# A change to a kernel

A Trainium2 kernel in raw Bass for eight cores. Each change is traced through the code before it is run; then its result is given, and at the end why.

## The inputs

From the reference program:

~~~python
kernel_name = 'mk_adaln_attn_ffn_d1_seqx_r4_9bdb05'
~~~

The reference program's inputs, by name, type and shape, before any split over the cores:

~~~text
x: float32 [4, 512, 512]
cond_2048: float32 [4, 512]
L0_cond_W_ih: float32 [512, 1536]
L0_cond_W_hh: float32 [512, 1536]
L0_cond_b_ih: float32 [1536]
L0_cond_b_hh: float32 [1536]
L0_attn_w_q_a: float32 [512, 384]
L0_attn_q_a_ln: float32 [384]
L0_attn_w_q_b: float32 [384, 3072]
L0_attn_w_kv_a: float32 [512, 192]
L0_attn_kv_a_ln: float32 [128]
L0_attn_w_kv_b: float32 [128, 4096]
L0_attn_w_out: float32 [2048, 512]
L0_cond2_rms_weight: float32 [512]
L0_cond2_Wk: float32 [512, 512]
L0_cond2_Wo: float32 [512, 512]
L0_cond2_ln_gamma: float32 [512]
L0_cond2_ln_beta: float32 [512]
L0_ffn_W_up: float32 [2048, 512]
L0_ffn_W_gate: float32 [2048, 512]
L0_ffn_W_down: float32 [512, 2048]
~~~

## The kernel

This version passes the check below. Parts that the changes do not touch are left out, as marked.

~~~python
from contextlib import ExitStack
import concourse.bass as bass
import numpy as np
from concourse import mybir
F32 = mybir.dt.float32
F16 = mybir.dt.float16
BF16 = mybir.dt.bfloat16
ACT = mybir.ActivationFunctionType
ALU = mybir.AluOpType
AX_X = mybir.AxisListType.X
NCORES = 8
P = 128
B, T, D = 4, 512, 512
HALVES = NCORES // B
C = D // P
NT = T // P
NH = 16
QL, KL = 384, 128
DN, DR, DV = 128, 64, 128
QC = QL // P
F = 2048
# ... lines 22 to 25 left out
QSCALE = float(1.0 / np.sqrt(DN + DR))
RMS_EPS = 1e-6
TERN_EPS = 1e-8
UP = 64.0
# ... lines 30 to 32 left out
GATES = 3
GC = GATES * C
TW = 512
NPIECE = 3 * C * F // TW
HALF_P = P // 2
WIDTHS = (P, HALF_P)
TILES = [(0, P)] + [(start, HALF_P) for start in range(P, T, HALF_P)]
UNITS = [(q, tuple(range(h, h + P // width))) for q, (_, width) in enumerate(TILES) for h in range(0, NH, P // width)]
NU = len(UNITS)
FIRST = [next(g for g, unit in enumerate(UNITS) if unit[0] == q) for q in range(len(TILES))]
FIRST_UNIT = {P: 13, HALF_P: 12}
LATENT = {P: dict(q=(1, 2, 3), kv=(4, 5), keep_q=3, keep_kv=5, squares=(4, 6), keys=7, sums=(7, 8), mean=8, diagonal=9,
                  spread=11, scale=11, parts=12, rows=13),
# ... lines 46 to 48 left out
PHASES = {P: dict(project_rope=1, project=1, copy_q=1, rotate=2, scores_latent=6, scores_rope=6, row_max=6, exponent=7,
                  normalise=7, turn_probs=9, copy_probs=9, values=11, copy_o=11, output=14),
          HALF_P: dict(project_rope=1, project=1, copy_q=1, rotate=1, scores_latent=4, scores_rope=5, row_max=5,
                       exponent=6, normalise=6, turn_probs=8, copy_probs=8, values=12, copy_o=12, output=15)}
SPLIT_PHASES = dict(low_q=2, low_probs=9)
SPLIT = len(TILES) - 2
# ... lines 55 to 63 stand in the diff
def flat(x):
    return x.rearrange("p a b -> p (a b)")
def rope_leads(g):
    return len(UNITS[g][1]) > 1 or UNITS[g][1][0] % 2 == 0
def ropes_until(g):
    return sum(rope_leads(i) for i in range(g + 1))
def background():
    parts = {}
    at = 0
    for g, (q, _) in enumerate(UNITS[:FIRST[-1]]):
# ... lines 74 to 77 left out
        phases = {**PHASES[pace], **(SPLIT_PHASES if before_last else AT_END[pace].get(FIRST[q + 1] - g, {}))}
# ... lines 79 to 87 left out
def key_chunks(q):
    end = sum(TILES[q])
    return [(k, min(P, end - k * P)) for k in range((end + P - 1) // P)]
def build(nc, a):
    tern_scratch = nc.dram_tensor("tern_scratch", [3, P, C * F], F16, kind="Internal").ap()
    with ExitStack() as ctx:
        def sem(name):
            return ctx.enter_context(nc.semaphore(name))
        def sb(stack, name, shape, dt=F32):
            return stack.enter_context(nc.sbuf_tensor(name, shape, dt))
        bank = [ctx.enter_context(nc.psum_tensor(f"bank{i}", [P, 512], F32)) for i in range(8)]
        ident = sb(ctx, "ident", [P, P])
# ... lines 100 to 102 left out
        x1_t = sb(ctx, "x1_t", [P, C, T])
# ... lines 104 to 110 left out
        ld_tern = [sem(f"ld_tern_{w}") for w in ("up", "gate", "down")]
        with ExitStack() as st:
            recurrence_and_attention(nc, a, tern_scratch, sem, lambda *r: sb(st, *r), bank, ident, ones, minus_half,
                                     x1_t, block_parts, w_scale, late, tern, ld_tern, mix_w, small, ld_small)
        with ExitStack() as st:
            mixing_and_expert(nc, a, sem, lambda *r: sb(st, *r), bank, ident, ones, minus_half, x1_t, block_parts, w_scale,
                              tern, ld_tern, mix_w, small, ld_small)
def recurrence_and_attention(nc, a, tern_scratch, sem, sb, bank, ident, ones, minus_half, x1_t, block_parts, w_scale, late,
# ... lines 119 to 127 stand in the diff
    wqk_mem = sb("wqk_mem", [P, NH * QL])
    wqk = wqk_mem[:].bitcast(F16).rearrange("p (h s n) -> p h s n", h=NH, s=2)
    w_raw = wqk_mem[:].rearrange("p (c n) -> p c n", c=C)
    wvo_mem = sb("wvo_mem", [P, NH * D])
    wvo = wvo_mem[:].bitcast(F16).rearrange("p (h s n) -> p h s n", h=NH, s=2)
    w_ih = wvo_mem[:, 0:3 * C * D].rearrange("p (c n) -> p c n", c=C)
    gate_in = late[:, 2 * half_cols:].rearrange("p (m t) -> p m t", m=GC)
# ... lines 135 to 142 left out
    fold_in = sb("fold_in", [P, 2, QL + KL + DV + D])
    fold_flat = flat(fold_in[:])
    prob, prob_t = (fold_flat[:, i * 2 * T:(i + 1) * 2 * T].rearrange("p (s n) -> p s n", s=2) for i in range(2))
# ... lines 146 to 159 left out
    w_qa = sb("w_qa", [P, 2, C, QL], F16)
    w_kva = sb("w_kva", [P, 2, C, 2 * P], F16)
    qa_raw = wvo_mem[:, 3 * C * D:3 * C * D + C * QL].rearrange("p (c n) -> p c n", c=C)
    kva_raw = wqk_mem[:, 12 * QL:12 * QL + C * 2 * P].rearrange("p (c n) -> p c n", c=C)
    rope = sb("rope", [P, T])
    rope_q = sb("rope_q", [P, 2, T])
    dup = sb("dup", [P, P])
    ident_bf = sb("ident_bf", [P, P], BF16)
    causal = sb("causal", [P, sum(WIDTHS)], BF16)
    ln_q = sb("ln_q", [P, QC])
    ln_kv = sb("ln_kv", [P, 1])
# ... lines 171 to 177 left out
    q_t = sb("q_t", [P, 2, P])
    q_rot = sb("q_rot", [P, 2, P])
    split_q = flat(q_t[:]).bitcast(F16).rearrange("p (i s n) -> p i s n", i=2, s=2)
    split_prob = flat(prob_t).bitcast(F16).rearrange("p (i s n) -> p i s n", i=2, s=2)
    split_kv = raw[:, 0].bitcast(F16).rearrange("p (s n) -> p s n", s=2)
    split_rows = raw[:, 1].bitcast(F16).rearrange("p (s k n) -> p s k n", s=2, k=NT)
    negmax = sb("negmax", [P, 2])
# ... lines 185 to 207 stand in the diff
    ld_mix, mix_high, mix_out = sem("ld_mix"), sem("mix_high"), sem("mix_out")
    blocks_summed, blocks_high = sem("blocks_summed"), sem("blocks_high")
# ... lines 210 to 214 left out
    keys_high, keys_low, q_low, probs_low = sem("keys_high"), sem("keys_low"), sem("q_low"), sem("probs_low")
# ... lines 216 to 220 left out
    h_done, h_low, h_put, h_kept = sem("h_done"), sem("h_low"), sem("h_put"), sem("h_kept")
# ... lines 222 to 228 left out
    tr_mm, pt_done, pv_mm, o_done, y_mm, x1_done = (sem("tr_mm"), sem("pt_done"), sem("pv_mm"), sem("o_done"),
                                                    sem("y_mm"), sem("x1_done"))
    GI_STEP = 2
# ... lines 232 to 238 stand in the diff
    LIMITS_SET = 3
    START = {start + width: q for q, (start, width) in enumerate(TILES[:-1])}
    def latent_at(t):
        for end, q in START.items():
            phases = LATENT[TILES[q][1]]
# ... lines 244 to 247 left out
    def vector_has_work(t):
        if any(name in ("low_q", "low_probs", "copy_o", "normalise", "row_max", "rotate", "add_attention", "sum_blocks")
               for name, _ in parts_at.get(t, ())):
            return True
        head, k = divmod(t - FOLD_STEP, FOLD_PACE)
        if 0 <= head < NH and (k != 1 or head % 2 == 0):
# ... lines 254 to 260 stand in the diff
        return sum(TERN_AT[2 * i + 2] < t for i in range(NPIECE))
    gi_cells = gate_in[:, 0:2 * C]
    turn_cells = turn[:].rearrange("p g k s -> p (g k) s")
# ... lines 264 to 271 stand in the diff
            sp.dma_start(x_t[:, :, 0:P], a["x_t"][:, :, 0:P]).then_inc(ld_x[0], 16)
            def load_whh(c):
                sp.dma_start(w_raw[:, c], a["w_hh"][:, c]).then_inc(ld_whh[c], 16)
            def load_wih(c):
# ... lines 276 to 305 stand in the diff
                        sp.wait_ge(mix_out, 4 * C)
                    if pair >= 2:
                        sp.wait_ge(rope_out, pair - 1)
                    sp.dma_start(w_rope_in[:, pair % 2], a["w_rope"][:, pair]).then_inc(ld_rope[pair % 2], 16)
            for name, dst in small.items():
                sp.dma_start(dst[:], a[name]).then_inc(ld_small, 16)
            sp.wait_ge(tern_stored, 16 * NPIECE)
            sp.wait_ge(r_and_s, 2 * T)
            sp.wait_ge(n_put, T)
            sp.wait_ge(rz_put, T)
            for w in range(3):
                sp.dma_start(tern[w], tern_scratch[w]).then_inc(ld_tern[w], 16)
        @block.tensor
# ... lines 319 to 324 stand in the diff
                    mm = pe.matmul((rope_bank, s_bank)[i % 2][:, 0:P], w_ih[:, c, m * P:m * P + P],
                                   x_t[:, c, tile * P:tile * P + P], start=(c == 0), stop=(c == C - 1))
                if part == 1:
                    mm.then_inc(gi_mm, 1)
            def fold_qk(head):
                pe.wait_ge(ld_fold[head % 2], head // 2 * 16 + 16)
                if head == 0:
                    pe.wait_ge(gi_first, 2)
                else:
                    pe.wait_ge(qk_out, head)
                for m in range(QC):
                    mm = pe.matmul(q_bank[:, m * P:m * P + P], fold_in[:, head % 2, m * P:m * P + P],
# ... lines 337 to 342 stand in the diff
                    pe.wait_ge(vo_out, head)
                cols = slice(half * D // 2, half * D // 2 + D // 2)
                mm = pe.matmul(rope_bank[:, cols], fold_in[:, head % 2, QL + KL:QL + KL + DV],
                               fold_in[:, head % 2, QL + KL + DV:][:, cols], start=True, stop=True)
# ... lines 347 to 430 left out
            def value_rows(q):
# ... lines 432 to 437 left out
                first, end = start // P * P, start + width
                pe.transpose(turn_bank[0:end - first, 0:P], kv_t[:, first:end], ident[:]).then_inc(kvr_mm, 1)
            def project_rope(g):
                q, heads = UNITS[g]
                width = TILES[q][1]
                if g == FIRST[q]:
                    pe.wait_ge(krot_done, q + 1)
                    pe.wait_ge(qlat_parts, q + 1)
                    if q == 0:
                        pe.wait_ge(rope_out, NH // 2)
                else:
                    pe.wait_ge(rot_done, g)
                for i in range(max(len(heads) // 2, 1)):
                    for m in range(QC):
                        for n, (w, part) in enumerate(PRODUCTS):
                            mm = pe.matmul(rope_bank[:, i * width:i * width + width],
                                           w_rope[:, heads[0] // 2 + i, w, m * P:m * P + P], q_parts[:, part, m, 0:width],
                                           start=(m == 0 and n == 0), stop=(m == QC - 1 and n == 2))
                mm.then_inc(rope_mm, 1)
# ... lines 457 to 470 stand in the diff
            def scores_latent(g):
                q, _ = UNITS[g]
                start, width = TILES[q]
                end = start + width
                if q >= SPLIT:
                    pe.wait_ge(q_low, g - SPLIT_UNIT + 1)
                    if g == FIRST[q]:
                        pe.wait_ge(keys_low, 2 * (q - SPLIT) + 3)
# ... lines 479 to 491 left out
            def scores_rope(g):
                q, _ = UNITS[g]
                start, width = TILES[q]
                end, mask = start + width, sum(w for w in WIDTHS if w > width)
# ... lines 496 to 500 left out
            def turn_probs(g):
                q, _ = UNITS[g]
                pe.wait_ge(norm_done, g + 1)
                if g == FIRST[q]:
                    if q >= SPLIT:
                        pe.wait_ge(keys_low, 2 * (q - SPLIT) + 4)
                    else:
                        pe.wait_ge(kvr_done, q + 1)
                if g == NU - 1:
                    pe.wait_ge(exp_done, g)
                elif g > SPLIT_UNIT:
                    pe.wait_ge(probs_low, g - SPLIT_UNIT)
                elif g > 0:
                    pe.wait_ge(pt_done, g)
                for k, rows in key_chunks(q):
                    tr = pe.transpose(turned_bank(g)[0:rows, k * P:k * P + P], prob[:, g % 2, k * P:k * P + rows], ident[:])
                tr.then_inc(tr_mm, 1)
            def values(g):
                q, _ = UNITS[g]
                if q >= SPLIT:
                    pe.wait_ge(probs_low, g - SPLIT_UNIT + 1)
                else:
                    pe.wait_ge(pt_done, g + 1)
                if g == FIRST[q]:
                    pe.wait_ge(lat_done, 4 * q + 4)
                else:
                    pe.wait_ge(o_done, g)
# ... lines 528 to 533 stand in the diff
                                           stop=(k == len(chunks) - 1 and n == 2))
                    mm.then_inc(pv_mm, 1)
                    return
                for k, rows in chunks:
                    mm = pe.matmul(o_bank[:, 0:P], kv_rows[0:rows, k, :], prob_t[0:rows, g % 2, k * P:k * P + P],
                                   start=(k == 0), stop=(k == len(chunks) - 1))
                mm.then_inc(pv_mm, 1)
            def output(g):
                q, heads = UNITS[g]
                width = TILES[q][1]
                pe.wait_ge(o_done, g + 1)
                if g == FIRST[q] and q > 0:
                    pe.wait_ge(x1_done, q)
                for i, head in enumerate(heads):
                    for c in range(C):
                        for n, (w, part) in enumerate(PRODUCTS):
                            mm = pe.matmul(y_bank[:, c * width:c * width + width], wvo[:, head, w, c * P:c * P + P],
                                           o_parts[:, g % 2, part, i * width:i * width + width],
                                           start=(head == 0 and c == 0 and n == 0),
                                           stop=(head == NH - 1 and c == C - 1 and n == 2), skip_group_check=True)
                mm.then_inc(y_mm, 1)
# ... lines 555 to 601 left out
            busy = set(range(GI_STEP, GI_STEP + N_GI))
            busy.update(FOLD_STEP + FOLD_PACE * head + k for head in range(NH) for k in range(3))
            for at, parts in parts_at.items():
# ... lines 605 to 624 stand in the diff
                between(t)
                if t not in busy:
                    if t > 0:
                        pe.wait_ge(turned, 3 * t)
                    stay_warm(rz_bank[0:1, 2 * P:4 * P], w_high[:, 0, 0:2 * P], WARM)
                step(t)
            last = len(TILES) - 1
# ... lines 632 to 673 stand in the diff
        def _(act):
            def split_high(c):
                act.wait_ge(ld_whh[c], 16)
                act.activation(w_high[:, c], w_raw[:, c], ACT.Copy).then_inc(w_split[0], 1)
            def split_low(c):
                act.wait_ge(w_split[1], c + 1)
                act.activation(w_low[:, c], w_raw[:, c], ACT.Copy, scale=LOW).then_inc(w_split[2], 1)
            def keep_gate_input(i):
                tile, m = divmod(i, GC)
                act.wait_ge(gi_mm, GATES + i - GC + 1)
                act.activation(gate_in[:, m, tile * P:tile * P + P], (rope_bank, s_bank)[i % 2][:, 0:P], ACT.Identity,
                               scale=UP * (2 if m >= 2 * C else 1), bias=in_bias[:, m:m + 1]).then_inc(gi_kept, 1)
            def step(t):
# ... lines 687 to 691 left out
                act.activation(h_arg[:, :, 1:4:2], n_sum[:, :, 5].unsqueeze(2).to_broadcast([P, C, 2]), ACT.Tanh,
                               scale=0.5 / UP).then_inc(n_gate, 1)
                if t + 1 < T:
                    put_rz(t + 1)
            def keep_state(t):
                act.wait_ge(h_done, 2 * t + 3)
                if t + 1 < T:
                    act.activation(h_arg[:, :, 0:3:2], h_full[:, :, 4].unsqueeze(2).to_broadcast([P, C, 2]), ACT.Copy,
                                   scale=1.0 / UP).then_inc(h_put, 1)
                    put_n(t + 1)
                act.wait_ge(h_low, t + 2)
# ... lines 703 to 708 stand in the diff
            def abs_sums(i):
                act.wait_ge(ld_raw[i % 2], i // 2 * 16 + 16)
                act.activation(abs_out[:], raw[:, i % 2], ACT.Abs,
                               accum_out=abs_part[:, i // (NPIECE // 3), i % (NPIECE // 3):i % (NPIECE // 3) + 1]
# ... lines 713 to 719 stand in the diff
                    act.activation(w_kva[:, 0, c], kva_raw[:, c], ACT.Copy, scale=UP).then_inc(lat_w_high, 1)
            def squares(q, i):
# ... lines 722 to 732 left out
            def keep_value_rows(q):
                rows = key_chunks(q)[-1][1]
                act.wait_ge(kvr_mm, q + 1)
                if q > 0:
                    act.wait_ge(pv_mm, FIRST[q])
# ... lines 738 to 743 left out
            def copy_q(g):
                act.wait_ge(proj_mm, g + 1)
# ... lines 746 to 752 stand in the diff
                act.wait_ge(max_done, g + 1)
                if g >= 2:
# ... lines 755 to 757 left out
            def keys_before(i):
                act.wait_ge(tern_done, 2 * NPIECE)
                act.wait_ge((lat_done, kvr_done)[i], (4 * SPLIT, SPLIT)[i])
                if i == 0:
                    act.activation(split_kv[:, 0, 0:SPLIT_KEYS], kv_t[:, 0:SPLIT_KEYS], ACT.Copy).then_inc(keys_high, 1)
# ... lines 763 to 773 left out
            def output_high(g):
                act.wait_ge(pv_mm, g + 1)
                if g >= 2:
                    act.wait_ge(y_mm, g - 1)
                act.activation(o_parts[:, g % 2, 0], o_bank[:, 0:P], ACT.Copy).then_inc(o_high, 1)
            def copy_probs(g):
                chunks = key_chunks(UNITS[g][0])
                act.wait_ge(tr_mm, g + 1)
                if g >= 2:
                    act.wait_ge(pv_mm, g - 1)
# ... lines 784 to 789 stand in the diff
                    k, rows = part
                    cp = act.activation(out[0:rows, k * P:k * P + P], turn_bank[0:rows, k * P:k * P + P], ACT.Copy)
                cp.then_inc(pt_done, 1)
            def between(t):
# ... lines 794 to 796 left out
                if 0 <= head < NH:
                    if k == 0:
                        act.wait_ge(qk_mm, head + 1)
# ... lines 800 to 852 left out
            for m in range(C):
                kept = act.activation(gate_in[:, m, 0:P], q_bank[:, m * P:m * P + P], ACT.Identity, scale=UP,
# ... lines 855 to 864 left out
            last = len(TILES) - 1
# ... lines 866 to 868 left out
            keep_keys(last)
            query_high(last)
            new_keys(last)
# ... lines 872 to 886 stand in the diff
            act.wait_ge(blocks_summed, NBLK)
            act.activation(block_parts[:, 0], block_t[:], ACT.Copy).then_inc(blocks_high, 1)
        @block.vector
        def _(dve):
# ... lines 891 to 901 stand in the diff
                    dve.tensor_reduce(pre[:, i], turn_sums[i], AX_X, ALU.add).then_inc(signal, 1)
                dve.wait_ge(rz_mm, t + 1)
                dve.wait_ge(rz_put, t + 1)
                dve.transpose(turn[:, 0, :, 1:33], rz_bank[:, 0:P]).then_inc(turned, 1)
                dve.transpose(turn[:, 1, 0:C // 2, 1:33], rz_bank[:, P:P + HALF_P]).then_inc(turned, 1)
                gate(0, r_pre)
                dve.transpose(turn[:, 1, C // 2:, 1:33], rz_bank[:, P + HALF_P:2 * P]).then_inc(turned, 1)
# ... lines 909 to 967 left out
            def rotate(g):
                q, heads = UNITS[g]
                start, width = TILES[q]
                dve.wait_ge(rope_mm, ropes_until(g))
                if g >= 2:
                    dve.wait_ge(s_mm, g - 1)
                for i, head in enumerate(heads):
                    rows = slice(head % 2 * DR, head % 2 * DR + DR)
                    for j in range(2):
                        mul = dve.tensor_tensor(q_rot[j * DR:j * DR + DR, g % 2, i * width:i * width + width],
                                                rope_bank[rows, i // 2 * width:i // 2 * width + width],
                                                rope_q[rows, j, start:start + width], ALU.mult)
                mul.then_inc(rot_done, 1)
            def low_keys_before(i):
# ... lines 982 to 987 left out
                dve.tensor_tensor(out, whole, high, ALU.subtract).then_inc(keys_low, 1)
            def low_new_keys(q):
                start, width = TILES[q]
                dve.wait_ge(keys_high, 2 * (q - SPLIT) + 3)
                dve.tensor_tensor(split_kv[:, 1, start:start + width], kv_t[:, start:start + width],
                                  split_kv[:, 0, start:start + width], ALU.subtract).then_inc(keys_low, 1)
            def low_new_rows(q):
                rows = key_chunks(q)[-1][1]
                dve.wait_ge(keys_high, 2 * (q - SPLIT) + 4)
                dve.tensor_tensor(split_rows[0:rows, 1, NT - 1, :], turn_bank[0:rows, 0:P],
# ... lines 998 to 1006 stand in the diff
                low = dve.tensor_tensor(split_prob[:, g % 2, 1, 0:whole], turned_bank(g)[:, 0:whole],
                                        split_prob[:, g % 2, 0, 0:whole], ALU.subtract)
                if rows < P:
# ... lines 1010 to 1012 left out
                low.then_inc(probs_low, 1)
            def row_max(g):
                end = sum(TILES[UNITS[g][0]])
# ... lines 1016 to 1018 left out
            def normalise(g):
                end = sum(TILES[UNITS[g][0]])
# ... lines 1021 to 1025 left out
            def copy_o(g):
                dve.wait_ge(o_high, g + 1)
                dve.tensor_tensor(o_parts[:, g % 2, 1], o_bank[:, 0:P], o_parts[:, g % 2, 0], ALU.subtract
                                  ).then_inc(o_done, 1)
            def add_attention(q):
                start, width = TILES[q]
                dve.wait_ge(y_mm, FIRST[q + 1] if q + 1 < len(TILES) else NU)
                dve.scalar_tensor_tensor(x1_t[:, :, start:start + width],
                                         y_bank[:, 0:C * width].rearrange("p (c n) -> p c n", c=C), 1.0 / UP,
                                         x1_t[:, :, start:start + width], ALU.mult, ALU.add).then_inc(x1_done, 1)
# ... lines 1036 to 1057 left out
            def sum_blocks(q):
                start, width = TILES[q]
                dve.wait_ge(x1_done, q + 1)
                for n in range(NBLK):
                    if start < n * BLK + BLK <= start + width:
                        dve.tensor_reduce(block_t[:, :, n:n + 1], x1_t[:, :, n * BLK:n * BLK + BLK], AX_X, ALU.add
                                          ).then_inc(blocks_summed, 1)
# ... lines 1065 to 1139 left out
            for x, value in ((n_coef[:, :, 0], 0.0), (n_coef[:, :, 1:3], 1.0), (n_coef[:, :, 4:6], 1.0), (n_bank[:], 0.0),
                             (h_coef[:, :, 0], 0.0), (h_coef[:, :, 1], -1.0), (h_coef[:, :, 3], 1.0),
                             (h_coef[:, :, 4], UP / 2), (h_coef[:, :, 5], 1.0), (h_coef[:, :, 6], 1.0 / LOW),
# ... lines 1143 to 1149 stand in the diff
                                     ).then_inc(bias_step, 1)
            dve.wait_ge(bias_step, 2)
            for cells in (slice(0, 2 * C), slice(2 * C, GC)):
                dve.tensor_scalar(in_bias[:, cells], in_bias[:, cells], UP, None, ALU.mult).then_inc(bias_step, 1)
            dve.wait_ge(cleared, 1)
            dve.tensor_scalar(h_parts[:, :, 6], h0[:], UP / LOW, None, ALU.mult)
            dve.tensor_scalar(h_parts[:, :, 5], h0[:], UP, None, ALU.mult).then_inc(h_done, 1)
# ... lines 1157 to 1170 stand in the diff
            last = len(TILES) - 1
            copy_o(FIRST[-1] - 1)
# ... lines 1173 to 1199 stand in the diff
            add_attention(last)
            sum_blocks(last)
# ... lines 1202 to 1204 left out
        def _(pool):
# ... lines 1206 to 1214 left out
            def roots(q):
                rows = TILES[q][1]
                pool.wait_ge(ms_done, 2 * q + 2)
                pool.tensor_tensor(rms[0:rows], rms[0:rows], minus_half[0:rows, 0:1].to_broadcast([rows, 2]), ALU.pow
                                   ).then_inc(rms_done, 1)
# ... lines 1220 to 1226 stand in the diff
                pool.wait_ge(abs_done, NPIECE - 1 + i)
                load_raw(i, NPIECE + i)
# ... lines 1229 to 1237 left out
def mixing_and_expert(nc, a, sem, sb, bank, ident, ones, minus_half, x1_t, block_parts, w_scale, tern, ld_tern, mix_w,
# ... lines 1239 to 1242 left out
    key_w, query, gamma_t, beta_t, half_pick = (small[n] for n in ("key_w", "query", "gamma_t", "beta_t", "half_pick"))
# ... lines 1244 to 1461 left out
def _tables():
    eye = np.eye(P, dtype=np.float32)
    half = np.arange(P) % DR
# ... lines 1465 to 1469 left out
    return {
# ... lines 1471 to 1475 left out
        "causal": np.concatenate([np.where(k[:, :w] > q[:, :w] % w, np.float32(-1e30), np.float32(0)) for w in WIDTHS],
                                 axis=1),
    }
def kernel(x, cond_2048, L0_cond_W_ih, L0_cond_W_hh, L0_cond_b_ih, L0_cond_b_hh, L0_attn_w_q_a, L0_attn_q_a_ln,
# ... lines 1480 to 1490 left out
    def gate_cols(w):
        rows = w.shape[0]
        r, z, n = (w[:, g * D:(g + 1) * D] for g in range(3))
        rz = np.stack([r.reshape(rows, 4, P), z.reshape(rows, 4, P)], axis=2).reshape(rows, RZ)
        return np.concatenate([rz, n.reshape(rows, 4, C, 32).transpose(0, 2, 1, 3).reshape(rows, D)], axis=1)
    def state_cols(w):
        rows = w.shape[0]
        return w.reshape(rows, GATES, 4, C, 32).transpose(0, 1, 3, 2, 4).reshape(rows, GATES * D)
    x, cond = np32(x), np32(cond_2048)
    b_ih, b_hh = (state_cols(np32(b)[None])[0].reshape(GC, P).T for b in (L0_cond_b_ih, L0_cond_b_hh))
    t = _tables()
    arrays = dict(t)
    arrays["causal"] = t["causal"].astype(ml_dtypes.bfloat16)
# ... lines 1504 to 1510 stand in the diff
    arrays["fold"] = np.concatenate([w_qb[:, :, :DN].transpose(1, 2, 0), w_kvb[:, :, :DN].transpose(1, 2, 0),
                                     w_kvb[:, :, DN:].transpose(1, 2, 0), w_o], axis=2)
# ... lines 1513 to 1516 left out
    w_kva = np32(L0_attn_w_kv_a)
    arrays["w_qa"] = state_tiles(np32(L0_attn_w_q_a))
    arrays["w_kva"] = state_tiles(np.concatenate([w_kva[:, :KL], rotary(w_kva[:, KL:])], axis=1))
# ... lines 1520 to 1527 left out
    arrays["ffn"] = np.stack([tiles(np32(w).T).reshape(P, -1) for w in (L0_ffn_W_up, L0_ffn_W_gate, L0_ffn_W_down)])
    def own(core):
        b, half = divmod(core, HALVES)
# ... lines 1531 to 1537 stand in the diff
    aps = {k: nc.dram_tensor(f"in_{k}", v.shape, mybir.dt.from_np(v.dtype), kind="ExternalInput").ap()
           for k, v in maps[0].items()}
# ... lines 1540 to 1544 left out
~~~

## The check

Each version is built for the chip and then run in the instruction-level simulator with its race detector on. The run must end, and the outputs must be finite and agree with the reference within bounds. A version can fail by a data race, a semaphore race, a deadlock, NaN or inf, wrong values, a read of memory that it has not written, or a refusal by the build. The simulator fills memory that was never written with NaN and refuses most reads of bytes that still belong to an earlier tile. The race detector takes semaphore waits and drains, with what follows from them, as order. Queue order serves between TensorE's matmuls and transposes, except in the row-tile case below; on another engine it does not order a compute instruction's write after an earlier compute instruction's read, whatever the distance. It also counts as data races, when nothing orders them, two engines on one PSUM bank and 32-partition quadrant, reads included; two matmuls from different row tiles of one tiling mode into one bank and quadrant; and two Pool instructions in which different Q7 cores both read or both write the same 16 partitions, the cores being counted from each operand's start partition. A wait on an engine's compute instruction covers its earlier compute instructions. Most reads of SBUF or PSUM bytes last written under another tensor's name are refused, padding included.

## Change 1, to the kernel above

~~~diff
--- before.py
+++ after.py
@@ -55,9 +55,9 @@
 SPLIT_UNIT = FIRST[SPLIT]
 SPLIT_KEYS = TILES[SPLIT][0]
 SPLIT_STEP = SPLIT_KEYS + HALF_P - 1
-AT_END = {P: {}, HALF_P: {2: dict(output=14), 1: dict(values=14, copy_o=14, output=17)}}
+AT_END = {P: {}, HALF_P: {2: dict(output=14), 1: dict(values=14, copy_o=14, output=16)}}
 WARM = 4
-WARM_LATENTS = (14, 6)
+WARM_LATENTS = (8, 6)
 WARM_DRAIN = 8
 WARM_MIX = (4, 24, 8, 6)
 HALF_TW = TW // 2
@@ -119,9 +119,8 @@
                              tern, ld_tern, mix_w, small, ld_small):
     x_t = sb("x_t", [P, C, T])
     parts_mem = sb("parts_mem", [P, QL + 2 * P])
-    in_bias = sb("in_bias", [P, GC])
-    state_bias = sb("state_bias", [P, GC])
-    h0 = sb("h0", [P, C])
+    first_mem = sb("first_mem", [P, 2 * GC + C])
+    in_bias, state_bias, h0 = first_mem[:, 0:GC], first_mem[:, GC:2 * GC], first_mem[:, 2 * GC:]
     half_cols = C * 3 * D // 2
     w_high = late[:, 0:half_cols].bitcast(F16).rearrange("p (c n) -> p c n", c=C)
     w_low = late[:, half_cols:2 * half_cols].bitcast(F16).rearrange("p (c n) -> p c n", c=C)
@@ -185,23 +184,28 @@
     row_sum = sb("row_sum", [P, 2])
     row_inv = sb("row_inv", [P, 2])
     rz_bank, n_bank, y_bank, q_bank, s_bank, turn_bank, rope_bank, o_bank = bank
+    def q_out(g):
+        return rz_bank if g > FIRST[-1] and (g - FIRST[-1]) % 2 else q_bank
     def turned_bank(g):
         return score_bank(g - 1) if g == NU - 1 else turn_bank
     def score_bank(g):
         return n_bank if g > FIRST[-1] and (g - FIRST[-1]) % 2 else s_bank
     ld_whh = [sem(f"ld_whh{c}") for c in range(C)]
-    ld_wih = [sem(f"ld_wih{c}") for c in range(C)]
-    ld_x = [sem("ld_x_first"), sem("ld_x_rest")]
+    ld_wih = [sem(f"ld_wih{c}") for c in range(C - 1)]
+    ld_wih_last = [sem(f"ld_wih_last_{gate}") for gate in ("r", "z", "n")]
+    ld_x = [sem(f"ld_x{tile}") for tile in range(NT)]
     ld_const = sem("ld_const")
     ld_att = sem("ld_att")
     ld_lat_w = [sem("ld_w_qa"), sem("ld_w_kva")]
     lat_w_high, lat_w_out = sem("lat_w_high"), sem("lat_w_out")
-    ld_fold = [sem("ld_fold0"), sem("ld_fold1")]
+    ld_fold = [sem("ld_fold_qk0"), sem("ld_fold_qk1")]
+    ld_fold_vo = [sem("ld_fold_vo0"), sem("ld_fold_vo1")]
     ld_raw = [sem("ld_raw0"), sem("ld_raw1")]
     cleared, filled = sem("cleared"), sem("filled")
     w_split = [sem("w_split_high"), sem("w_split_rest"), sem("w_split_low")]
     bias_step = sem("bias_step")
-    gi_mm, gi_kept, gi_first = sem("gi_mm"), sem("gi_kept"), sem("gi_first")
+    gi_mm, gi_kept, gi_first, gi_rest = sem("gi_mm"), sem("gi_kept"), sem("gi_first"), sem("gi_rest")
+    FIRST_COLS = 16
     qk_mm, qk_high, qk_out = sem("qk_mm"), sem("qk_high"), sem("qk_out")
     vo_mm, vo_high, vo_out = sem("vo_mm"), sem("vo_high"), sem("vo_out")
     ld_rope, rope_high, rope_out = [sem("ld_rope0"), sem("ld_rope1")], sem("rope_high"), sem("rope_out")
@@ -232,7 +236,7 @@
     N_GI = 2 * GC * (NT - 1)
     FOLD_STEP = GI_STEP + N_GI + 2
     FOLD_PACE = 3
-    ABS_STEP = 2
+    ABS_STEP = 8
     MIX_STEP, MIX_PACE = 33, 4
     LAT_W_STEP = 15
     LIMIT_STEP = ABS_STEP + 2 * NPIECE + 2
@@ -254,7 +258,8 @@
             return True
         _, r, phases = latent_at(t)
         return r is not None and r in [phases[name] for name in ("keep_q", "keep_kv", "mean", "diagonal", "scale", "parts")]
-    TERN_AT = [t for t in range(LIMIT_STEP + 2, T) if not vector_has_work(t)][:2 * NPIECE + 1]
+    TERN_AT = [t for t in range(LIMIT_STEP + 2, SPLIT_STEP - 3) if not vector_has_work(t)]
+    TERN_AT = [TERN_AT[j * len(TERN_AT) // (2 * NPIECE + 1)] for j in range(2 * NPIECE + 1)]
     assert len(TERN_AT) == 2 * NPIECE + 1 and TERN_AT[-1] < SPLIT_STEP
     tern_at = {t: j for j, t in enumerate(TERN_AT)}
     def pieces_before(t):
@@ -264,8 +269,8 @@
     turn_sums = [turn[:, i, :, 0:3] for i in range(2)]
     n_terms = n_bank[:, 0:6 * C].rearrange("p (m s) -> p m s", s=6)
     h_arg = n_bank[:, 8 * C:16 * C].rearrange("p (m s) -> p m s", s=8)
-    N_CONST = 4
-    N_ATT = 8
+    N_CONST = 1
+    N_ATT = 19
     with nc.Block() as block:
         @block.sync
         def _(sp):
@@ -276,30 +281,54 @@
                 sp.dma_start(w_ih[:, c], a["w_ih"][:, c]).then_inc(ld_wih[c], 16)
             load_whh(0)
             load_wih(0)
-            for dst, src in ((ident, "ident"), (in_bias, "in_bias"), (state_bias, "state_bias"), (h0, "h0")):
-                sp.dma_start(dst[:], a[src]).then_inc(ld_const, 16)
             load_whh(1)
             load_whh(2)
             load_wih(1)
             load_whh(3)
             load_wih(2)
-            load_wih(3)
-            sp.dma_start(x_t[:, :, P:], a["x_t"][:, :, P:]).then_inc(ld_x[1], 16)
-            sp.dma_start(qa_raw, a["w_qa"]).then_inc(ld_lat_w[0], 16)
+            sp.dma_start(first_mem[:], a["first"]).then_inc(ld_const, 16)
+            for g in range(GATES):
+                cols = slice(g * D, g * D + D)
+                sp.dma_start(w_ih[:, C - 1, cols], a["w_ih"][:, C - 1, cols]).then_inc(ld_wih_last[g], 16)
+            def load_x(tile):
+                cols = slice(tile * P, tile * P + P)
+                sp.dma_start(x_t[:, :, cols], a["x_t"][:, :, cols]).then_inc(ld_x[tile], 16)
+            load_x(1)
+            for c in range(C):
+                sp.wait_ge(h_kept, 5 + c)
+                sp.dma_start(qa_raw[:, c], a["w_qa"][:, c]).then_inc(ld_lat_w[0], 16)
             sp.wait_ge(w_split[2], C)
-            sp.dma_start(kva_raw, a["w_kva"]).then_inc(ld_lat_w[1], 16)
-            for dst, src in ((rope, "rope"), (rope_q, "rope_q"), (dup, "dup"),
-                             (ident_bf, "ident_bf"), (causal, "causal"), (ln_q, "ln_q"), (ln_kv, "ln_kv"),
-                             (x1_t, "x_t")):
-                sp.dma_start(dst[:], a[src]).then_inc(ld_att, 16)
+            for c in range(C):
+                sp.wait_ge(h_kept, 12 + c)
+                sp.dma_start(kva_raw[:, c], a["w_kva"][:, c]).then_inc(ld_lat_w[1], 16)
+            for tile in (2, 3):
+                sp.wait_ge(h_kept, 14 + 2 * tile)
+                load_x(tile)
+            late_loads = [(ident, "ident"), (rope, "rope"), (dup, "dup"), (ident_bf, "ident_bf"), (causal, "causal"),
+                          (ln_q, "ln_q"), (ln_kv, "ln_kv")]
+            halves = [(rope_q[:, j, half:half + T // 2], a["rope_q"][:, j, half:half + T // 2])
+                      for j in range(2) for half in (0, T // 2)]
+            quarters = [(x1_t[:, c, half:half + T // 2], a["x_t"][:, c, half:half + T // 2])
+                        for c in range(C) for half in (0, T // 2)]
+            pieces = [(dst[:], a[src]) for dst, src in late_loads] + halves + quarters
+            assert len(pieces) == N_ATT
             for i in range(2 * C):
                 if i > 0:
                     sp.wait_ge(mix_out, 2 * i)
+                else:
+                    sp.wait_ge(h_kept, 25)
                 sp.dma_start(mix_in, a[("wk_t", "wo_t")[i // C]][:, i % C]).then_inc(ld_mix, 16)
+                for j, (dst, src) in enumerate(pieces[3 * i:3 * i + 3]):
+                    if j > 0 and i > 0:
+                        sp.wait_ge(h_kept, MIX_STEP + MIX_PACE * (i - 1) + 3 + j)
+                    sp.dma_start(dst, src).then_inc(ld_att, 16)
             for head in range(NH):
                 if head >= 2:
                     sp.wait_ge(vo_mm, head - 1)
-                sp.dma_start(fold_in[:, head % 2], a["fold"][head]).then_inc(ld_fold[head % 2], 16)
+                sp.dma_start(fold_in[:, head % 2, 0:QL + KL], a["fold"][head, :, 0:QL + KL]).then_inc(ld_fold[head % 2], 16)
+                if head >= 2:
+                    sp.wait_ge(qk_mm, head)
+                sp.dma_start(fold_in[:, head % 2, QL + KL:], a["fold"][head, :, QL + KL:]).then_inc(ld_fold_vo[head % 2], 16)
                 if head % 2 == 0:
                     pair = head // 2
                     if pair == 0:
@@ -319,6 +348,10 @@
         def _(pe):
             def gate_input(i, part):
                 tile, m = divmod(i, GC)
+                if part == 0 and m == 0:
+                    pe.wait_ge(ld_x[tile], 16)
+                if part == 0 and i == GC:
+                    pe.wait_ge(gi_rest, 1)
                 if part == 0 and i >= GC + 2:
                     pe.wait_ge(gi_kept, i - GC - 1)
                 for c in (2 * part, 2 * part + 1):
@@ -337,6 +370,8 @@
                                    fold_in[:, head % 2, QL:QL + KL], start=True, stop=True)
                 mm.then_inc(qk_mm, 1)
             def fold_vo(head, half):
+                if half == 0:
+                    pe.wait_ge(ld_fold_vo[head % 2], head // 2 * 16 + 16)
                 if half == 0 and head == 0:
                     pe.wait_ge(gi_kept, GC * (NT - 1))
                 elif half == 0:
@@ -457,14 +492,16 @@
             def project(g):
                 q, heads = UNITS[g]
                 width = TILES[q][1]
-                if g > FIRST[q] and q >= SPLIT:
+                if g > FIRST[-1]:
+                    pe.wait_ge(q_low, g - 1 - SPLIT_UNIT)
+                elif g > FIRST[q] and q >= SPLIT:
                     pe.wait_ge(q_low, g - SPLIT_UNIT)
                 elif g > FIRST[q]:
                     pe.wait_ge(q_copied, g)
                 for i, head in enumerate(heads):
                     for m in range(QC):
                         for n, (w, part) in enumerate(PRODUCTS):
-                            mm = pe.matmul(q_bank[:, i * width:i * width + width], wqk[:, head, w, m * P:m * P + P],
+                            mm = pe.matmul(q_out(g)[:, i * width:i * width + width], wqk[:, head, w, m * P:m * P + P],
                                            q_parts[:, part, m, 0:width], start=(m == 0 and n == 0),
                                            stop=(m == QC - 1 and n == 2))
                 mm.then_inc(proj_mm, 1)
@@ -528,6 +565,8 @@
                 chunks = key_chunks(q)
                 if q >= SPLIT:
                     for k, rows in chunks:
+                        if g == NU - 1 and k == NT // 2:
+                            pe.wait_ge(probs_low, g - SPLIT_UNIT + 2)
                         for n, (w, part) in enumerate(PRODUCTS):
                             mm = pe.matmul(o_bank[:, 0:P], split_rows[0:rows, w, k, :],
                                            split_prob[0:rows, g % 2, part, k * P:k * P + P], start=(k == 0 and n == 0),
@@ -605,20 +644,24 @@
                 if any(name in ("project", "scores_latent", "scores_rope", "values", "output") for name, _ in parts):
                     busy.add(at)
             for end in START:
-                busy.update(range(end + 1, end + LATENT[TILES[START[end]][1]]["kv"][1] + 1))
+                phases = LATENT[TILES[START[end]][1]]
+                busy.update(range(end + 1, end + phases["kv"][1] + 1))
+                busy.update(end + r for r in (*phases["sums"], phases["spread"]))
             pe.wait_ge(cleared, 1)
             pe.wait_ge(filled, 2)
             pe.wait_ge(ld_x[0], 16)
             for c in range(C):
-                pe.wait_ge(ld_wih[c], 16)
                 for g, out in enumerate((q_bank, y_bank, s_bank)):
+                    if c == C - 1:
+                        pe.wait_ge(ld_wih_last[g], 16)
+                    elif g == 0:
+                        pe.wait_ge(ld_wih[c], 16)
                     for k in range(C):
                         m = g * C + k
                         mm = pe.matmul(out[:, k * P:k * P + P], w_ih[:, c, m * P:m * P + P], x_t[:, c, 0:P],
                                        start=(c == 0 and k == 0), stop=(c == C - 1), skip_group_check=True)
                     if c == C - 1:
                         mm.then_inc(gi_mm, 1)
-            pe.wait_ge(ld_x[1], 16)
             pe.wait_ge(w_split[0], C)
             pe.wait_ge(w_split[2], C)
             for t in range(T):
@@ -632,42 +675,40 @@
             def warm(count):
                 stay_warm(rz_bank[0:1, 0:2 * P], wqk[:, 0, 0, 0:2 * P], count)
             pe.wait_ge(turned, 3 * T)
-            values(FIRST[-1] - 1)
             for m in range(QC):
                 latent_q(last, m)
+            values(FIRST[-1] - 1)
             for i in range(2):
                 latent_kv(last, i)
-            output(FIRST[-1] - 1)
             spread_keys(last)
             for half in range(2):
                 square_sums(last, half)
+            output(FIRST[-1] - 1)
             warm(WARM_LATENTS[0])
             spread_rms(last)
             warm(WARM_LATENTS[1])
             value_rows(last)
             first = FIRST[-1]
-            def projections(g):
-                if rope_leads(g):
-                    project_rope(g)
-                project(g)
-            projections(first)
+            project_rope(first)
+            project(first)
+            project(first + 1)
+            project_rope(first + 1)
             for v in range(first, NU):
                 scores_latent(v)
                 scores_rope(v)
                 if v >= first + 2:
                     values(v - 2)
-                if v + 1 < NU:
-                    projections(v + 1)
-                    if v >= first + 1:
-                        turn_probs(v - 1)
-                    if v >= first + 2:
-                        output(v - 2)
-            turn_probs(NU - 2)
-            output(NU - 3)
+                if v + 2 < NU:
+                    project_rope(v + 2)
+                    project(v + 2)
+                if first + 1 <= v:
+                    turn_probs(v - 1)
+                if v >= first + 2:
+                    output(v - 2)
             turn_probs(NU - 1)
             values(NU - 2)
+            output(NU - 2)
             values(NU - 1)
-            output(NU - 2)
             output(NU - 1)
             warm(WARM_DRAIN)
         @block.scalar
@@ -703,6 +744,8 @@
                 act.activation(hist[:, :, :, t].rearrange("p s c -> p c s"), h_parts[:, :, 4:6], ACT.Copy
                                ).then_inc(h_kept, 1)
             def put_n(t):
+                if t == FIRST_COLS:
+                    act.wait_ge(gi_rest, 1)
                 act.activation(n_terms[:, :, 5], gate_in[:, 2 * C:, t], ACT.Copy).then_inc(n_put, 1)
             def put_rz(t):
                 act.activation(turn_cells[:, :, 0], gi_cells[:, :, t], ACT.Copy).then_inc(rz_put, 1)
@@ -713,7 +756,7 @@
                                ).then_inc(abs_done, 1)
             def split_latent_weights(i):
                 c = i % C
-                act.wait_ge(ld_lat_w[i // C], 16)
+                act.wait_ge(ld_lat_w[i // C], 16 * C)
                 if i < C:
                     act.activation(w_qa[:, 0, c], qa_raw[:, c], ACT.Copy, scale=UP).then_inc(lat_w_high, 1)
                 else:
@@ -746,7 +789,7 @@
                 if g >= 2:
                     act.wait_ge(s_mm, g - 1)
                 split = UNITS[g][0] >= SPLIT
-                act.activation(split_q[:, g % 2, 0] if split else q_t[:, g % 2], q_bank[:, 0:P], ACT.Copy,
+                act.activation(split_q[:, g % 2, 0] if split else q_t[:, g % 2], q_out(g)[:, 0:P], ACT.Copy,
                                scale=QSCALE / UP).then_inc(q_copied, 1)
             def exponent(g):
                 end = sum(TILES[UNITS[g][0]])
@@ -784,6 +827,10 @@
                 whole = [k for k, rows in chunks if rows == P]
                 part = chunks[-1] if chunks[-1][1] < P else None
                 out = split_prob[:, g % 2, 0] if UNITS[g][0] >= SPLIT else prob_t[:, g % 2]
+                if g == NU - 1:
+                    for half in (slice(0, T // 2), slice(T // 2, T)):
+                        act.activation(out[:, half], turned_bank(g)[:, half], ACT.Copy).then_inc(pt_done, 1)
+                    return
                 if whole:
                     cp = act.activation(out[:, 0:len(whole) * P], turned_bank(g)[:, 0:len(whole) * P], ACT.Copy)
                 if part:
@@ -872,15 +919,15 @@
             keep_value_rows(last)
             first = FIRST[-1]
             copy_q(first)
+            copy_q(first + 1)
             for v in range(first, NU):
-                if v + 1 < NU:
-                    if v >= first + 2:
-                        output_high(v - 2)
-                    copy_q(v + 1)
+                if v >= first + 2:
+                    output_high(v - 2)
+                if v + 2 < NU:
+                    copy_q(v + 2)
                 exponent(v)
                 if v >= first + 1:
                     copy_probs(v - 1)
-            output_high(NU - 3)
             copy_probs(NU - 1)
             output_high(NU - 2)
             output_high(NU - 1)
@@ -891,11 +938,12 @@
             def split_rest(c):
                 dve.wait_ge(w_split[0], c + 1)
                 dve.tensor_tensor(w_raw[:, c], w_raw[:, c], w_high[:, c], ALU.subtract).then_inc(w_split[1], 1)
-            def keep_first_inputs(g, bank):
+            def keep_first_inputs(g, bank, start, end):
                 cells = slice(g * C, g * C + C)
                 return dve.scalar_tensor_tensor(
-                    gate_in[:, cells, 0:P], bank[:].rearrange("p (k n) -> p k n", k=C), UP * (2 if g == 2 else 1),
-                    in_bias[:, cells].unsqueeze(2).to_broadcast([P, C, P]), ALU.mult, ALU.add)
+                    gate_in[:, cells, start:end], bank[:].rearrange("p (k n) -> p k n", k=C)[:, :, start:end],
+                    UP * (2 if g == 2 else 1), in_bias[:, cells].unsqueeze(2).to_broadcast([P, C, end - start]),
+                    ALU.mult, ALU.add)
             def step(t):
                 def gate(i, signal):
                     dve.wait_ge(turned, 3 * t + 1 + 2 * i)
@@ -998,9 +1046,16 @@
                                   split_rows[0:rows, 0, NT - 1, :], ALU.subtract).then_inc(keys_low, 1)
             def low_q(g):
                 dve.wait_ge(q_copied, g + 1)
-                dve.scalar_tensor_tensor(split_q[:, g % 2, 1], q_bank[:, 0:P], QSCALE / UP, split_q[:, g % 2, 0], ALU.mult,
-                                         ALU.subtract).then_inc(q_low, 1)
+                dve.scalar_tensor_tensor(split_q[:, g % 2, 1], q_out(g)[:, 0:P], QSCALE / UP, split_q[:, g % 2, 0],
+                                         ALU.mult, ALU.subtract).then_inc(q_low, 1)
             def low_probs(g):
+                if g == NU - 1:
+                    for half in range(2):
+                        cols = slice(half * T // 2, half * T // 2 + T // 2)
+                        dve.wait_ge(pt_done, g + 1 + half)
+                        dve.tensor_tensor(split_prob[:, g % 2, 1, cols], turned_bank(g)[:, cols],
+                                          split_prob[:, g % 2, 0, cols], ALU.subtract).then_inc(probs_low, 1)
+                    return
                 dve.wait_ge(pt_done, g + 1)
                 chunks = key_chunks(UNITS[g][0])
                 whole, (k, rows) = sum(rows == P for _, rows in chunks) * P, chunks[-1]
@@ -1143,7 +1198,8 @@
                              (h_coef[:, :, 7], 0.0), (h_parts[:], 0.0), (rz_bank[:], 0.0)):
                 fill = dve.memset(x, value)
             fill.then_inc(cleared, 1)
-            split_rest(0)
+            for c in range(C):
+                split_rest(c)
             dve.wait_ge(ld_const, 16 * N_CONST)
             dve.tensor_tensor(in_bias[:, 0:2 * C], in_bias[:, 0:2 * C], state_bias[:, 0:2 * C], ALU.add).then_inc(bias_step, 1)
             dve.scalar_tensor_tensor(in_bias[:, 2 * C:], in_bias[:, 2 * C:], 2.0, state_bias[:, 2 * C:], ALU.mult, ALU.add
@@ -1157,14 +1213,12 @@
             dve.wait_ge(h_done, 1)
             dve.scalar_tensor_tensor(h_parts[:, :, 4], h0[:], UP, h_parts[:, :, 5], ALU.mult, ALU.subtract
                                      ).then_inc(h_low, 1)
-            split_rest(1)
-            for c in range(2, C):
-                split_rest(c)
             dve.wait_ge(bias_step, 4)
-            for g, out in ((1, y_bank), (2, s_bank)):
-                dve.wait_ge(gi_mm, g + 1)
-                kept = keep_first_inputs(g, out)
-            kept.then_inc(gi_first, 1)
+            dve.wait_ge(gi_mm, 2)
+            keep_first_inputs(1, y_bank, 0, P)
+            dve.wait_ge(gi_mm, 3)
+            keep_first_inputs(2, s_bank, 0, FIRST_COLS).then_inc(gi_first, 1)
+            keep_first_inputs(2, s_bank, FIRST_COLS, P).then_inc(gi_rest, 1)
             for t in range(T):
                 step(t)
                 between(t)
@@ -1173,27 +1227,29 @@
             for i in range(3):
                 keep_latents(last, i)
             mean_squares(last)
-            add_attention(last - 1)
             rms_on_diagonal(last)
             scale_latents(last)
             query_low(last)
             low_new_keys(last)
             low_new_rows(last)
-            sum_blocks(last - 1)
             first = FIRST[-1]
             rotate(first)
             low_q(first)
+            rotate(first + 1)
+            low_q(first + 1)
+            add_attention(last - 1)
             for v in range(first, NU):
                 row_max(v)
-                if v + 1 < NU:
-                    if v >= first + 2:
-                        copy_o(v - 2)
-                    rotate(v + 1)
-                    low_q(v + 1)
+                if v >= first + 2:
+                    copy_o(v - 2)
+                if v + 2 < NU:
+                    rotate(v + 2)
+                    low_q(v + 2)
                 normalise(v)
                 if v >= first + 1:
                     low_probs(v - 1)
-            copy_o(NU - 3)
+                if v == first:
+                    sum_blocks(last - 1)
             low_probs(NU - 1)
             copy_o(NU - 2)
             copy_o(NU - 1)
@@ -1220,7 +1276,9 @@
             pool.memset(ones[:], 1.0).then_inc(filled, 1)
             pool.memset(minus_half[:], -0.5).then_inc(filled, 1)
             for i in range(NPIECE):
-                if i >= 2:
+                if i < 2:
+                    pool.wait_ge(h_kept, 3 * i + 2)
+                else:
                     pool.wait_ge(abs_done, i - 1)
                 load_raw(i, i)
             for i in range(2):
@@ -1504,7 +1562,6 @@
     arrays["ident_bf"] = t["ident"].astype(ml_dtypes.bfloat16)
     arrays["w_ih"] = tiles(state_cols(np32(L0_cond_W_ih)))
     arrays["w_hh"] = state_tiles(gate_cols(np32(L0_cond_W_hh)))
-    arrays["in_bias"], arrays["state_bias"] = b_ih, b_hh
     w_qb = np32(L0_attn_w_q_b).reshape(QL, NH, DN + DR)
     w_kvb = np32(L0_attn_w_kv_b).reshape(KL, NH, DN + DV)
     w_o = np32(L0_attn_w_out).reshape(NH, DV, D)
@@ -1531,7 +1588,8 @@
         pick = np.zeros((P, HALVES), np.float32)
         pick[:, half] = 1
         return {"x_t": x[b].T.reshape(C, P, T).transpose(1, 0, 2),
-                "h0": cond[b].reshape(4, C, 32).transpose(0, 2, 1).reshape(P, C), "half_pick": pick}
+                "first": np.concatenate([b_ih, b_hh, cond[b].reshape(4, C, 32).transpose(0, 2, 1).reshape(P, C)], axis=1),
+                "half_pick": pick}
     arrays = {k: np.ascontiguousarray(v) for k, v in arrays.items()}
     maps = [{**arrays, **{k: np.ascontiguousarray(v) for k, v in own(core).items()}} for core in range(NCORES)]
     nc = bacc.Bacc("TRN2", target_bir_lowering=False)
~~~

### Trace

1. Hunks in order.
- Constants: AT_END output 17→16, WARM_LATENTS.
- `in_bias`, `state_bias`, `h0` become slices of `first_mem` [P, 28].
- `q_out(g)`: rz_bank for odd offsets in the last tile. `ld_wih` split, `ld_x` per tile, `ld_fold_vo`, `gi_rest`, FIRST_COLS=16.
- ABS_STEP 8; TERN_AT spread. N_CONST 1, N_ATT 19.
- SP: loads reordered and paced by `h_kept`; fold load in two pieces.
- PE: waits in `gate_input`, `fold_vo`, `project`, `values`; first input loop; tail reordered.
- ACT: `put_n` wait, `ld_lat_w` count, `copy_q` bank, last `copy_probs` in halves, tail.
- DVE: `keep_first_inputs` by columns, `split_rest` earlier, last `low_probs` in halves, tail.
- Pool: `h_kept` waits on the first two raw loads. Host: "first" array.

2. Do the counts agree? late_loads 7 + halves 4 + quarters 8 = 19 = N_ATT. Slices `pieces[3 * i:3 * i + 3]` over i=0..7 reach index 23, so all 19 go out. "first" has 12+12+4 = 28 columns, and `first_mem` has 2·12+4 = 28. These agree.

3. Can SP's new waits stall the recurrence? qa waits h_kept 5..8 and kva 12..15, while their consumers start at LAT_W_STEP=15. x tiles 2 and 3 wait 18 and 20; with N_GI=72 from step 2, tile 2 is needed near step 26 and tile 3 near 50. Mix load i=0 waits 25 against step 33. The last paced wait before mix load i+1 is h_kept 33+4(i−1)+5 = 34+4i, and that mix runs at 37+4i. No cycle appears. kva_raw columns 4608..5631 lie in `w_raw[3]`; `sp.wait_ge(w_split[2], C)` precedes them.

4. Fold pieces: for head 2, `vo_mm` ≥1 frees both parts of buffer 0, then `qk_mm` ≥2 follows head 1's qk, which depends on nothing loaded after that wait. For head 15, the waits are vo_mm 14 and qk_mm 15, the same pattern. `fold_qk` reads columns up to QL+KL, `fold_vo` the rest under `ld_fold_vo`. Closed.

5. First inputs: DVE writes n columns 0..15 with `gi_first`, then 16..127 with `gi_rest`. ACT's `put_n(16)` waits gi_rest. PE reuses s_bank at i=13, after i==GC=12 has waited gi_rest. gi_first still follows the y_bank read. Closed.

6. `split_rest` for all c now precedes the bias work. Each needs only `w_split[0]` from ACT and `ld_whh`. The order of ACT's split calls is left out, so nothing beyond that is claimed. The moved `ident` now arrives under `ld_att`; its early waits are also left out, though the visible uses belong to the attention part.

7. TERN_AT: NPIECE=48, so 97 entries are picked from range(108, 444). The new comprehension would duplicate entries if fewer than 97 steps were free. What `vector_has_work` relies on is partly hidden. The earlier form took 97 from steps from 102 on and asserted the last was below 447, which leaves the count undetermined but gives no shown fault.

8. Tail units: NU=64, first=56, SPLIT_UNIT=48. project(57) goes to rz_bank after `turned` 3T and q_low≥8. project(58) into q_bank waits q_low≥9, so low_q(56) is done. project(59) into rz_bank waits 10, so low_q(57) is done. project(63) waits 14, so low_q(61) is done. The final `warm(WARM_DRAIN)` writes rz_bank after scores(63) waited for low_q(63). The bank alternation holds.

9. Cycle in the tail? At v=56: PE scores(56), project_rope(58) with rot_done 58 (rotate(57) precedes DVE's loop), project(58). ACT copy_q(58), exponent(56). DVE row_max(56), rotate(58) with s_mm 57, low_q(58), normalise(56). At v=58: PE values(56) needs probs_low 9, supplied by DVE at v=57; output(56) needs copy_o(56), which needs output_high(56), both at v=58 after values(56). x1_done 6 comes from add_attention(5) before the loop, fed by output(55). At v=63: values(61), turn_probs(62), output(61). The printed order moves on. Hidden waits in `latent_q`, now ahead of values(55), cannot be checked.

10. The last unit in halves: g=63, `turned_bank(63)` = score_bank(62); 62−56=6 is even, so it is s_bank, a single [P, 512] F32 bank of 2 KiB per partition. Is the turn-in ordered? turn_probs(63) waits exp_done 63, and ACT's `act.wait_ge(tr_mm, g + 1)` follows it. Then ACT runs:
`act.activation(out[:, half], turned_bank(g)[:, half], ACT.Copy).then_inc(pt_done, 1)` for columns 0..255 and then 256..511, raising pt_done to 64 and 65. No wait stands between the two.

11. What does DVE do against that? For half 0: `dve.wait_ge(pt_done, g + 1 + half)` = 64, then `tensor_tensor` reads `turned_bank(g)[:, cols]`, columns 0..255 of s_bank. pt_done 64 is raised by ACT's first half alone. ACT's second half, reading s_bank columns 256..511 on all 128 partitions, is neither before DVE's read (that would take 65) nor after it (ACT waits on nothing from DVE). Could the distinct columns save it? The Trainium skill's PSUM page says ScalarE reading and VectorE reading one bank × quadrant collide even at disjoint columns, and must be guarded by bank × quadrant. The check counts reads too. Partitions 0..127 share all four quadrants. Nothing closes this one.

12. The old path had a single pt_done after the whole copy, so DVE followed ACT in that bank. The other side of the halves is fine: probs_low reaches 16 and 17, and values(63) waits 16 at k=0 and 17 at k=2; split_prob halves are disjoint SBUF columns.

13. Forecast: no printed line stops the run from reaching unit 63, and there DVE's first half and ACT's second half access s_bank unordered on every schedule. That PSUM bank conflict should be reported as a data race. The hidden duplicates in TERN_AT and the hidden latent waits are only possible faults and rank below it.

Verdict before the run: it fails with a data race (chance of passing: 4 in 100).

### Result

The version failed with a data race.

~~~text
PsumBankConflict: PSUM bank conflict (core 0): DVE READ(bank4) and the earlier Activation READ(bank4) both use PSUM bank 4, partitions 0-31, and nothing orders them: the earlier instruction is Activation instruction #4055 and engine DVE is only synchronized with Activation instructions through #4054.
Prior Instruction I-47548 : ACT Activation out=[dt.float16@fold_in_set+3328:[[4608, 128], [1, 256]]] in=[dt.float32@bank4_set+256:[[512, 128], [1, 256]], 0, 1, 0] func=ActivationFunctionType.Copy  update:S[pt_done]++1
Current Instruction I-58012 : DVE TensorTensor wait:S[pt_done]>=64 out=[dt.float16@fold_in_set+3584:[[4608, 128], [1, 256]]] in=[dt.float32@bank4_set:[[512, 128], [1, 256]], dt.float16@fold_in_set+3072:[[4608, 128], [1, 256]]] op=AluOpType.subtract  update:S[probs_low]++1
~~~

## Trying a fix

Steps 10 and 11 found this fault: bank4 is `s_bank`, #4055 (I-47548, +256) is ACT's second half, and I-58012 is DVE's first subtract, released at `pt_done` 64. It must wait for 65, raised by that half. Delaying DVE keeps both split copies and the two `probs_low` counts.

~~~diff
--- before.py
+++ after.py
@@ -1053,5 +1053,5 @@
                     for half in range(2):
                         cols = slice(half * T // 2, half * T // 2 + T // 2)
-                        dve.wait_ge(pt_done, g + 1 + half)
+                        dve.wait_ge(pt_done, g + 2)
                         dve.tensor_tensor(split_prob[:, g % 2, 1, cols], turned_bank(g)[:, cols],
                                           split_prob[:, g % 2, 0, cols], ALU.subtract).then_inc(probs_low, 1)
~~~

With g = 63 both subtracts wait for 65, so both ACT reads of `s_bank` precede every DVE read. The second ACT copy waits on nothing from DVE, so no cycle forms, and `probs_low` still reaches 16 and 17 for `values(63)`. No space or total changes. The later `copy_o(62)`, `output(62)` and `values(63)` keep their waits on `o_high` and `o_done`. What remains is a fault hidden behind this one in the left-out second part, which seems unlikely. Chance of passing: 91 in 100.

The patched version passed the check.

The run confirms that waiting for `pt_done` 65 orders these reads; the patched version was not run on a chip. The patch cures the fault and gives up the overlap of DVE's first subtract with ACT's second copy. "It must wait for 65" is too strong: turning the second half into another free bank would also do. "every DVE read" holds for the two subtracts; `row_max(62)` likely reads `s_bank` earlier.

## Why change 1 failed

The rule is the checker's, repeated on the Trainium skill's PSUM page: two engines on one bank and quadrant conflict when nothing orders their accesses, reads and disjoint columns included. Before the change, one `pt_done` increment after the whole copy protected these lines.

A run on a chip would be harmed whenever the two reads overlap: that page measured error 1004 and mostly wrong data. This kernel was not run on one.

The trace in hindsight. The forecast was right, and steps 10 and 11 decided it. Step 12 also names what protected the earlier version.

Steps 6, 7 and 9 rest partly on left-out lines: the order of ACT's split calls, the early waits on `ident`, part of what `vector_has_work` relies on, and the waits in `latent_q`. The failing run settles that none of them stopped it before unit 63. The patched version leaves those places as they were, and it passed, so the doubts about them did not come true in the simulator.

To carry over. When one copy out of a PSUM bank is split into parts that signal separately so that ScalarE and VectorE overlap, check that the producer's remaining reads of that bank and quadrant are ordered before or after each consumer's accesses to it, since disjoint columns do not separate them.
